# A change to a kernel

A Trainium2 kernel in raw Bass. Each change is traced through the code before it is run; then its result is given, and at the end why.

## The kernel

This version passes the check below. Parts that the changes do not touch are left out, as marked.

~~~python
from contextlib import ExitStack
import concourse.bass as bass
from concourse import mybir
P = 128
BATCH, SEQ, D, NSTATE = 4, 512, 256, 128
E, I, TOPK = 8, 512, 2
TOKENS = BATCH * SEQ
TILES = TOKENS // P
PB = SEQ // P
KD = D // P
KI = I // P
W3 = KD * I
W2 = 2 * W3
WSTEP = W2 + KI * D
MROW = 3 * D
# ... lines 16 to 18 left out
FIRST_TILES = 1
LATER_TILES = 3
FIRST_CAP = FIRST_TILES * P
# ... lines 22 to 28 stand in the diff
YRING = 6
F32 = mybir.dt.float32
BF16 = mybir.dt.bfloat16
F16 = mybir.dt.float16
I32 = mybir.dt.int32
U32 = mybir.dt.uint32
ALU = mybir.AluOpType
ACT = mybir.ActivationFunctionType
AX_X = mybir.AxisListType.X
C_ID = 0
C_UP = C_ID + P
C_IOTA = C_UP + P
C_TOK = C_IOTA + P
C_TIE = C_TOK + 2 * TILES
C_TRASH = C_TIE + E
# ... lines 44 to 61 stand in the diff
        def sb(name, cols, dt=F32):
            return ctx.enter_context(nc.sbuf_tensor(name, [P, cols], dt))
        def sem(name):
            return ctx.enter_context(nc.semaphore(name))
        first_dram = nc.dram_tensor("batch0_normalised_rows", (SEQ, D), F32, kind="Internal").ap()
        h2_dram = nc.dram_tensor("h2_gb_comb_rows", (TOKENS, HROW), F32, kind="Internal").ap()
        mod_dram = nc.dram_tensor("mod_rows", (BATCH, 3 * D), F32, kind="Internal").ap()
        w = sb("experts", E * WSTEP)
        x = sb("x", TILES * D)
        wmod = sb("wmod", 2 * KD * MROW)
        const = sb("const", C_END)
# ... lines 73 to 81 left out
        ga_d = sb("ga_d", WC)
# ... lines 83 to 91 stand in the diff
        minus_mean = [sb(f"minus_mean{n}", PB) for n in range(2)]
# ... lines 93 to 100 left out
        minus_half = sb("minus_half", PB)
# ... lines 102 to 108 stand in the diff
        stateT = sb("stateT", SEQ)
        R = PB * E
        TE = TILES * E
        NP = TOPK * TILES
        NB = TOPK * PB
        REST = BATCH - 1
        logit = sb("logit", BATCH * TOPK * R)
# ... lines 116 to 137 left out
        first_low = sb("first_gates_low", NB, F16)
        first_rest = sb("first_gates_rest", NB)
        first_gates = sb("first_gates", NB * 2 * E, F16)
# ... lines 141 to 144 left out
        key = sb("key", NP)
# ... lines 146 to 160 stand in the diff
        extra_of = sb("extra_of", E)
        extra_before = sb("extra_before", E * E)
        extra_first = sb("extra_first", E)
# ... lines 164 to 170 stand in the diff
        SLOTS = E + COLS
        empty = sb("empty", SLOTS)
# ... lines 173 to 179 stand in the diff
        assert MROW + ROWS_MOD * HROW <= BATCH * MROW and E * D <= ROWS_SHARED * HROW
        assert (ROWS_SHARED + ROWS_FREE) * HROW <= 2 * KD * MROW
        first_rows_of = [wmod[:, n * D:(n + 1) * D] for n in range(E)]
        later_rows_of = [mod_all[:, MROW + n * HROW:MROW + (n + 1) * HROW] for n in range(ROWS_MOD)] + \
            [wmod[:, (ROWS_SHARED + n) * HROW:(ROWS_SHARED + n + 1) * HROW] for n in range(ROWS_FREE)] + \
            [wmod[:, n * HROW:(n + 1) * HROW] for n in range(ROWS_SHARED)]
        first_gb = mod_all[:, 2 * D:MROW]
        WIDE = LATER_TILES * P
        rowsT = [work[:, 0:KD * WIDE], hT[:, 0:KD * WIDE]]
        silu = [stateT[:, 0:I], first_hot[:, :].bitcast(F32)[:, 0:I]]
        actT_first = [work[:, KD * P:KD * P + I], hT[:, KD * P:KD * P + I]]
        actT_later = [x[:, 0:KI * WIDE], x[:, KI * WIDE:2 * KI * WIDE]]
# ... lines 192 to 205 stand in the diff
        xhatT_ps = bank[0:2]
        state_ps = bank[2]
        attn_ps = bank[3:5]
        c_ga_ps = bank[0:2]
        row_a_ps = bank[5:7]
        row_b_ps = bank[5:7]
        h2T_ps = bank[5:7]
        logit_ps = bank[7][:, 0:R]
        first_rank_ps = bank[7][:, 0:R + E]
        first_tab_ps = bank[7][:, 0:E]
        first_gate_ps = bank[7][:, 0:2 * E]
        rank_ps = bank[7][:, 0:TE + E]
        tab_ps = bank[7][:, 0:COLS]
        col_a_ps = bank[7]
        col_b_ps = bank[7]
        warm_ps = bank[0]
        up1_ps = [bank[0], bank[3]]
# ... lines 223 to 229 stand in the diff
        x_second_loaded = sem("x_batch1_loaded")
# ... lines 231 to 235 left out
        w_loaded = [sem(f"expert{e}_weights_loaded") for e in range(E)]
# ... lines 237 to 297 left out
        tab_ready = sem("slot_table_psum_ready")
# ... lines 299 to 304 stand in the diff
        up1_ready = sem("up1_psum_ready")
# ... lines 306 to 332 stand in the diff
                return ap[b * SEQ:(b + n) * SEQ, :].rearrange("(j p) d -> p j d", p=P)
            def tiles(t, b, n):
                return t[:, b * PB * D:(b + n) * PB * D].rearrange("p (j d) -> p j d", d=D)
            def load_expert(e):
                cut = e * WSTEP + W2
                for c0, c1 in ((e * WSTEP, cut), (cut, (e + 1) * WSTEP)):
                    sp.dma_start(w[:, c0:c1], w_in[:, c0:c1]).then_inc(w_loaded[e], 16)
            def by_tile(t):
                return t.rearrange("p (j d) -> p j d", d=D)
            def store_x1(b):
                sp.wait_ge(x1_ready, 2 * b + 2)
                sp.dma_start(x_rows(out, b, 1), tiles(x, b, 1)).then_inc(x1_stored if b else first_x1_stored, 16)
            def store_h2(b):
                sp.wait_ge(h2_ready, b + 1)
                sp.dma_start(h2_dram[b * SEQ:(b + 1) * SEQ, 0:D].rearrange("(j p) d -> p j d", p=P),
                             by_tile(xhat2[b])).then_inc(h2_stored[b], 16)
            def store_combine(b0, b1, done):
                sp.dma_start(h2_dram[b0 * SEQ:b1 * SEQ, 2 * D:HROW].rearrange("(j p) e -> p j e", p=P),
                             combine[:, b0 * R:b1 * R].rearrange("p (j e) -> p j e", e=E)).then_inc(done, 16)
            half = KD * MROW
            sp.dma_start(cond[:, :], cond_in).then_inc(cond_loaded, 16)
            sp.dma_start(tiles(x, 0, 1), x_rows(x_in, 0, 1)).then_inc(x_first_loaded, 16)
            sp.dma_start(wmod[:, 0:half], wmod_in[:, 0:half]).then_inc(wmod_a_loaded, 16)
            sp.dma_start(const[:, :], const_in).then_inc(const_loaded, 16)
# ... lines 357 to 361 left out
            sp.dma_start(tiles(x, 1, 1), x_rows(x_in, 1, 1)).then_inc(x_second_loaded, 16)
            sp.dma_start(tiles(x, 2, 2), x_rows(x_in, 2, 2)).then_inc(x_rest_loaded, 16)
# ... lines 364 to 372 left out
            sp.dma_start(first_dram.rearrange("(j p) d -> p j d", p=P), by_tile(xhat2[0])).then_inc(first_rows_stored, 16)
# ... lines 374 to 396 left out
        def _(pool):
# ... lines 398 to 401 left out
            def power1(b):
                pool.wait_ge(var_ready, b + 1)
                pool.tensor_tensor(rstd[b % 2][:, :], var_eps[b % 2][:, :], minus_half[:, :], ALU.pow).then_inc(rstd_ready, 1)
                if b >= 2:
                    pool.wait_ge(rstd_ready, b + 1)
                    pool.tensor_tensor(shift[b % 2][:, :], minus_mean[b % 2][:, :], rstd[b % 2][:, :], ALU.mult)\
                        .then_inc(shift_ready, 1)
            def power2(b):
# ... lines 410 to 413 left out
                pool.wait_ge(rstd2_ready, b + 1)
# ... lines 415 to 421 stand in the diff
                    to, source = rows_of_tile(s), h2_dram
                    shared = s - E - ROWS_MOD - ROWS_FREE
                    if s >= E + RING:
# ... lines 425 to 441 stand in the diff
            power2(0)
# ... lines 443 to 447 left out
            for s in range(4):
                fetch(s)
# ... lines 450 to 455 left out
            for u in plan:
                if u.number == E - 3:
                    pool.wait_ge(from_ready, 1)
                    pool.wait_ge(gb_stored, 16 * BATCH)
                    pool.wait_ge(first_comb_stored, 16)
# ... lines 461 to 498 stand in the diff
            act.activation(cond_silu[:, :], cond[:, :], ACT.Silu).then_inc(cond_done, 1)
# ... lines 500 to 534 left out
            act.activation(mod_row[0:BATCH, 2 * D:3 * D], row_a_ps[1][0:BATCH, 0:D], ACT.Copy).then_inc(row_a_done, 1)
# ... lines 536 to 542 left out
            def copy_c_ga(n):
                act.wait_ge(c_ga_ps_ready, n + 1)
                act.activation(c_ga[:, n * 512:(n + 1) * 512], c_ga_ps[n][:, :], ACT.Copy).then_inc(c_ga_ready, 1)
# ... lines 546 to 572 left out
            def copy_rowsT(u):
                act.wait_ge(rowsT_ps_ready, u.number + 1)
                if u.number < E:
                    for k in range(KD):
                        c = k * BATCH
                        last = act.activation(rowsT[u.number % 2][:, k * P:(k + 1) * P],
                                              rowsT_ps[0][:, k * P:(k + 1) * P], ACT.Identity,
# ... lines 580 to 585 stand in the diff
                        .then_inc(rowsT_ready, 1)
            def silu_step(st, width):
                act.wait_ge(up1_ready, st + 1)
                if st >= 2:
                    act.wait_ge(act_ready, st - 1)
                act.activation(silu[st % 2][:, 0:width], up1_ps[st % 2][:, 0:width], ACT.Silu).then_inc(silu_ready, 1)
            copy_rowsT(plan[0])
            normalize2(BATCH - 1)
            for u in plan:
                for st in u.steps:
                    silu_step(st, u.width * u.blocks)
                    if st == u.steps[0] and u.number + 1 < UNITS:
                        copy_rowsT(plan[u.number + 1])
                if u.number == 0:
# ... lines 600 to 622 stand in the diff
                if b < 2:
# ... lines 624 to 626 left out
                for k in range(KD):
                    for q in range(PB):
                        last = pe.transpose(xhatT_ps[k][:, q * P:(q + 1) * P],
                                            xhat[:, q * D + k * P:q * D + (k + 1) * P], ident)
                    last.then_inc(xhatT_ready, 1)
            def mod_rows(ps, half):
                for n, (col0, width) in enumerate(((0, 512), (512, 256))):
                    for k in range(KD):
                        c0 = (half * KD + k) * MROW + col0
# ... lines 636 to 648 left out
            def state_in(b):
                for k in range(KD):
                    pe.wait_ge(hT_ready, KD * b + k + 1)
                    last = pe.matmul(state_ps[:, :], bT[:, k * NSTATE:(k + 1) * NSTATE], hT[:, k * SEQ:(k + 1) * SEQ],
                                     start=(k == 0), stop=(k == KD - 1))
                last.then_inc(state_ps_ready, 1)
            def attn(b, half):
                if half == 0:
                    pe.wait_ge(diag_ready, b + 1)
                    pe.wait_ge(c_ga_ready, b // 2 + 1)
                    pe.wait_ge(state_ready, b + 1)
                if b:
                    pe.wait_ge(x1_ready, 2 * b - 1 + half)
                for q in (2 * half, 2 * half + 1):
                    o = attn_ps[q // 2]
                    c0 = (q % 2) * D
                    pe.matmul(o[:, c0:c0 + D], stateT[:, q * P:(q + 1) * P], c_ga[:, b * D:(b + 1) * D],
                              start=True, stop=False)
                    for k in range(KD):
                        last = pe.matmul(o[:, c0 + k * P:c0 + (k + 1) * P], hT[:, k * SEQ + q * P:k * SEQ + (q + 1) * P],
                                         diag[:, b * D + k * P:b * D + (k + 1) * P], start=False, stop=(k == KD - 1))
                    if q % 2:
                        last.then_inc(attn_ready, 1)
# ... lines 672 to 678 left out
            def logits(b):
                pe.wait_ge(h2T_ready, KD * (b + 1))
                if b == 1:
                    pe.wait_ge(first_to_ready, 1)
                if b == 2:
                    pe.wait_ge(first_gate_read, 1)
                if b:
                    pe.wait_ge(logits_out, b)
                for q in range(PB):
                    for k in range(KD):
                        last = pe.matmul(logit_ps[:, q * E:(q + 1) * E],
                                         h2T[:, k * SEQ + q * P:k * SEQ + (q + 1) * P], gw[:, k * E:(k + 1) * E],
                                         start=(k == 0), stop=(k == KD - 1))
                last.then_inc(logits_ready, 1)
# ... lines 693 to 746 left out
            state_in(1)
            attn(1, 0)
            transpose_xhat2(0)
# ... lines 750 to 759 stand in the diff
            state_in(3)
            logits(1)
            attn(3, 0)
            transpose_xhat2(2)
            first_gate_table()
            def transpose_rows(u):
                if u.number >= 1:
                    pe.wait_ge(rowsT_ready, u.number)
                if u.number == E:
                    pe.wait_ge(to_ready, 1)
# ... lines 770 to 781 stand in the diff
                if st >= 2:
                    pe.wait_ge(free, st - 1)
# ... lines 784 to 791 stand in the diff
            def down(u):
                pe.wait_ge(act_ready, u.steps[-1] + 1)
                for t, s in enumerate(u.tiles):
# ... lines 795 to 803 stand in the diff
                pe.wait_ge(logits_out, BATCH)
# ... lines 805 to 810 left out
            def later_table():
                pe.wait_ge(rank_read, 1)
                pe.wait_ge(col_hot_ready, 1)
                for n in range(NP):
                    if n % NB == 0:
                        pe.wait_ge(lo_hot_ready, n // NB + 1)
                    last = pe.matmul(tab_ps, lo_hot[:, n * P:(n + 1) * P], col_hot[:, n * COLS:(n + 1) * COLS],
                                     start=(n == 0), stop=(n == NP - 1))
                last.then_inc(tab_ready, 1)
# ... lines 820 to 845 stand in the diff
                if u.number == 5:
                    later_table()
# ... lines 848 to 903 stand in the diff
            def link(ins):
                ins.then_inc(dve_done, 1)
                steps[0] += 1
                dve.wait_ge(dve_done, steps[0])
            def x_tile(b, q):
                return x[:, (b * PB + q) * D:(b * PB + q + 1) * D]
            def moments(st, mv):
# ... lines 911 to 913 left out
            def statistics(b):
# ... lines 915 to 921 left out
                dve.tensor_scalar(var_eps[b % 2][:, :], mv[:, 1:2 * PB:2], EPS, None, ALU.add).then_inc(var_ready, 1)
# ... lines 923 to 931 left out
            def residual(b, halves=(0, 1)):
                for g in halves:
                    dve.wait_ge(attn_ready, 2 * b + g + 1)
                    xs = x[:, (b * PB + 2 * g) * D:(b * PB + 2 * g + 2) * D]
                    dve.tensor_tensor(xs, attn_ps[g][:, :], xs, ALU.add).then_inc(x1_ready, 1)
# ... lines 937 to 946 left out
                dve.tensor_scalar(var_eps2[:, :], mean_var2[:, 1:2 * PB:2], EPS, None, ALU.add).then_inc(var2_ready, 1)
# ... lines 948 to 954 left out
            def choice(t, b, c):
                if b == 0:
                    return t[:, c * R:(c + 1) * R]
                at = TOPK * R + c * REST * R + (b - 1) * R
# ... lines 959 to 963 left out
            def by_expert(ap):
                return ap.rearrange("p (n e) -> p n e", e=E)
            def best_of(t, b):
                return t[:, b * R:(b + 1) * R].rearrange("p (q e) -> p e q", e=E)[:, 0:TOPK, :]
            def choose(b):
                dve.wait_ge(logits_ready, b + 1)
                link(dve.tensor_copy(score(b, 0), logit_ps))
                for q in range(PB):
                    c0 = b * R + q * E
# ... lines 973 to 975 left out
                for q in range(PB):
                    c0 = b * R + q * E
                    last = dve.max_index(best_at[:, c0:c0 + E], best[:, c0:c0 + E], score(b, 0)[:, q * E:(q + 1) * E])
                link(last)
                c0, per = (0, PB) if b == 0 else (NB + (b - 1) * PB, REST * PB)
# ... lines 981 to 989 left out
            def distances(g):
# ... lines 991 to 999 left out
                dve.tensor_tensor(each(below[:, 0:n]), tops, each(scores), ALU.subtract).then_inc(below_ready, 1)
# ... lines 1001 to 1013 left out
            def combine_weights(g):
# ... lines 1015 to 1018 left out
                c0 = R if g else 0
# ... lines 1020 to 1046 left out
            def rows_from(c0, c1, ps, done):
                dve.tensor_scalar(row_from[:, c0:c1], ps, -1.0, 0.0, ALU.add, ALU.max).then_inc(done, 1)
            def rows_to(c0, c1, ps, done):
# ... lines 1050 to 1052 left out
                dve.scalar_tensor_tensor(row_to[:, c0:c1], token1[:, c0:c1], -1.0, empty[:, c0:c1], ALU.add, ALU.add)\
                    .then_inc(done, 1)
            def first_gate_rows():
                dve.wait_ge(first_gate_ps_ready, 1)
                link(dve.tensor_copy(first_gate[:, :], first_gate_ps[:, 0:E]))
                dve.scalar_tensor_tensor(first_gate[:, :], first_gate_ps[:, E:2 * E], 1.0 / 2048.0, first_gate[:, :],
                                         ALU.mult, ALU.add).then_inc(first_gate_read, 1)
            def modulate_rows(b):
# ... lines 1061 to 1066 left out
                t = xhat2[b].rearrange("p (j d) -> p j d", d=D)
                link(dve.tensor_tensor(t, t, row(1), ALU.mult))
                dve.tensor_tensor(t, t, row(0), ALU.add).then_inc(h2_ready, 1)
            def extra_counts():
# ... lines 1071 to 1079 stand in the diff
                link(dve.tensor_scalar(key_base[:, :], extra_first[:, :], 32.0, float(P), ALU.mult, ALU.add))
                link(dve.tensor_tensor(key_base[:, :], key_base[:, :], first_count[:, :], ALU.subtract))
            def later_keys():
                link(dve.tensor_tensor(by_expert(rank_key[:, :]), by_expert(rank_ps[:, 0:TE]),
                                       key_base[:, :].unsqueeze(1).to_broadcast((P, TILES, E)), ALU.add))
                for g in range(2):
                    nb = REST if g else 1
                    base = rank_key[:, (R if g else 0):(BATCH * R if g else R)]
                    last = dve.tensor_tensor(group(slot_pick, g).rearrange("p (c r) -> p c r", c=TOPK),
                                             group(pick, g).rearrange("p (c r) -> p c r", c=TOPK),
                                             base.unsqueeze(1).to_broadcast((P, TOPK, nb * R)), ALU.mult)
                link(last)
# ... lines 1092 to 1109 stand in the diff
                dve.wait_ge(h2T_ready, KD * BATCH)
                dve.wait_ge(logits_ready, BATCH)
                dve.tensor_tensor(col_hot.rearrange("p (n s) -> p n s", s=COLS),
                                  iota_h[:, E:E + COLS].unsqueeze(1).to_broadcast((P, NP, COLS)),
                                  col[:, :].unsqueeze(2).to_broadcast((P, NP, COLS)), ALU.is_equal)\
                    .then_inc(col_hot_ready, 1)
            def slot_hots(b):
                for n in range(b * NB, (b + 1) * NB):
                    j = n % PB if n < NB else PB + (n - NB) % (REST * PB)
                    last = dve.tensor_scalar(lo_hot[:, n * P:(n + 1) * P], iota_h[:, :], lo_f[:, n:n + 1],
                                             const[:, C_TOK + j:C_TOK + j + 1], ALU.is_equal, ALU.mult)
# ... lines 1121 to 1124 left out
                rows_to(E, SLOTS, tab_ps, to_ready)
# ... lines 1126 to 1139 stand in the diff
                dve.wait_ge(up3_ready, st + 1)
# ... lines 1141 to 1151 stand in the diff
                    if s < E:
                        gate_y(s, first_gate[:, s:s + 1], first_gb)
                    else:
                        r = rows_of_tile(s)
                        gate_y(s, r[:, 2 * D + u.expert:2 * D + u.expert + 1], r[:, D:2 * D])
# ... lines 1157 to 1172 left out
            dve.tensor_tensor(ga_d[:, :].rearrange("p (k b) -> p k b", b=BATCH),
                              ga.rearrange("p (k b) -> p k b", b=BATCH),
                              dT[:, :].unsqueeze(2).to_broadcast((P, KD, BATCH)), ALU.mult).then_inc(ga_d_ready, 1)
# ... lines 1176 to 1248 left out
            first_unit(plan[5])
            later_rows()
            first_unit(plan[6])
            extra_tables()
            first_unit(plan[7])
            for s in range(PB):
# ... lines 1255 to 1282 stand in the diff
    from concourse.bass_utils import run_bass_kernel_spmd
# ... lines 1284 to 1291 left out
    const = np.zeros((P, C_END), np.float32)
# ... lines 1293 to 1295 left out
    const[:, C_TOK:C_TOK + 2 * TILES] = 1 + np.arange(P)[:, None] + P * np.tile(np.arange(TILES), 2)
# ... lines 1297 to 1316 left out
~~~

## The check

Each version is built for the chip and then run in the instruction-level simulator with its race detector on. The run must end, and the outputs must be finite and agree with the reference within bounds. A version can fail by a data race, a semaphore race, a deadlock, NaN or inf, wrong values, a read of memory that it has not written, or a refusal by the build. The simulator fills memory that was never written with NaN and refuses most reads of bytes that still belong to an earlier tile. The race detector takes semaphore waits and drains, with what follows from them, as order. Queue order serves between TensorE's matmuls and transposes, except in the row-tile case below; on another engine it does not order a compute instruction's write after an earlier compute instruction's read, whatever the distance. It also counts as data races, when nothing orders them, two engines on one PSUM bank and 32-partition quadrant, reads included; two matmuls from different row tiles of one tiling mode into one bank and quadrant; and two Pool instructions in which different Q7 cores both read or both write the same 16 partitions, the cores being counted from each operand's start partition. A wait on an engine's compute instruction covers its earlier compute instructions. Most reads of SBUF or PSUM bytes last written under another tensor's name are refused, padding included.

## Change 1, to the kernel above

~~~diff
--- before.py
+++ after.py
@@ -22,7 +22,9 @@
 STATIC = E * (FIRST_TILES + LATER_TILES)
 LATER = E * LATER_TILES
 EXTRA = 4
-EXTRA_MAX = (TOPK * TOKENS - TOPK * FIRST_CAP) // P - TOPK * LATER_TILES
+PACKED = 64
+PACKED_AFTER = (E - 5, E - 4, E - 3, E - 2)
+EXTRA_MAX = (TOPK * TOKENS - TOPK * FIRST_CAP - TOPK * LATER_TILES * P) // PACKED
 COLS = LATER + EXTRA_MAX
 HROW = 2 * D + E
 RING = 9
@@ -44,18 +46,30 @@
 C_BEFORE = C_TRASH + 1
 C_END = C_BEFORE + E * E
 class Unit:
-    def __init__(self, number, expert, tiles, blocks, first_step):
-        self.number, self.expert, self.tiles, self.blocks = number, expert, tiles, blocks
-        self.width = len(tiles) * P
+    def __init__(self, number, expert, tiles, columns, blocks, first_step):
+        self.number, self.expert, self.tiles, self.columns, self.blocks = number, expert, tiles, columns, blocks
+        self.slots = PACKED if expert is None else P
+        self.width = len(tiles) * self.slots
         self.steps = range(first_step, first_step + KI // blocks)
+        self.packed = columns[0] - STATIC if expert is None else None
 def units():
-    made, tile, step = [], 0, 0
-    for count, blocks in ((FIRST_TILES, KI), (LATER_TILES, 1)):
-        for e in range(E):
-            made.append(Unit(len(made), e, range(tile, tile + count), blocks, step))
-            tile += count
-            step += KI // blocks
-    return made
+    made = []
+    def add(expert, columns, blocks):
+        tile = made[-1].tiles[-1] + 1 if made else 0
+        step = made[-1].steps[-1] + 1 if made else 0
+        made.append(Unit(len(made), expert, range(tile, tile + len(columns)), columns, blocks, step))
+    for e in range(E):
+        add(e, [e], KI)
+    packed = STATIC
+    for e in range(E):
+        add(e, [E + q * E + e for q in range(LATER_TILES)], 1)
+        if e in PACKED_AFTER:
+            add(None, [packed], KI)
+            packed += 1
+    always = len(made)
+    for n in range(EXTRA, EXTRA_MAX):
+        add(None, [STATIC + n], KI)
+    return made[:always], made[always:]
 def build(nc, x_in, bT_in, c_in, dT_in, gw_in, w_in, cond_in, wmod_in, const_in, out):
     ctx = ExitStack()
     with ctx:
@@ -83,9 +97,9 @@
         mod_row = sb("mod_row", 2 * MROW)
         row_tmp = sb("row_tmp", 2 * D)
         mod_all = sb("mod_all", BATCH * 3 * D)
-        attn_w = sb("attn_w", 2 * BATCH * D)
+        attn_w = sb("attn_w", 2 * BATCH * D + PB * D)
         c_ga = attn_w[:, 0:BATCH * D]
-        diag = attn_w[:, BATCH * D:]
+        diag = attn_w[:, BATCH * D:2 * BATCH * D]
         stats = sb("stats", PB * 6)
         mean_var = [sb(f"mean_var{n}", PB * 2) for n in range(2)]
         var_eps = [sb(f"var_eps{n}", PB) for n in range(2)]
@@ -102,7 +116,7 @@
         work = sb("work", 4 * PB * D)
         xhat = work[:, 0:PB * D]
         xhat2_late = sb("xhat2_late", 2 * PB * D)
-        xhat2 = [work[:, PB * D:2 * PB * D], sb("xhat2_odd", PB * D), xhat2_late[:, 0:PB * D], xhat2_late[:, PB * D:]]
+        xhat2 = [work[:, PB * D:2 * PB * D], attn_w[:, 2 * BATCH * D:], xhat2_late[:, 0:PB * D], xhat2_late[:, PB * D:]]
         hT = work[:, 2 * PB * D:3 * PB * D]
         h2T = work[:, 3 * PB * D:4 * PB * D]
         c_scaled = xhat2[0]
@@ -146,15 +160,19 @@
         key_i = sb("key_i", NP, I32)
         lo_i = sb("lo_i", NP, I32)
         tile_i = sb("tile_i", NP, I32)
+        half_i = sb("half_i", NP, I32)
+        upper_i = sb("upper_i", NP, I32)
         extra_i = sb("extra_i", NP, I32)
         lo_f = sb("lo_f", NP)
         tile_f = sb("tile_f", NP)
+        half_f = sb("half_f", NP)
+        upper_f = sb("upper_f", NP)
         extra_f = sb("extra_f", NP)
         col_static = sb("col_static", NP)
         col_extra = sb("col_extra", NP)
         col = sb("col", NP, F16)
         lo_hot = attn_w[:, :].bitcast(F16)[:, 0:NP * P]
-        col_hot = h2T.bitcast(F16)[:, 0:NP * COLS]
+        col_hot = work[:, 4 * PB * D - NP * COLS // 2:].bitcast(F16)
         cnt_i = sb("cnt_i", E, I32)
         left = sb("left", E)
         tiles_i = sb("tiles_i", E, I32)
@@ -164,7 +182,7 @@
         extra_end = sb("extra_end", E)
         past = sb("past", EXTRA_MAX * E)
         extra_expert = sb("extra_expert", EXTRA_MAX)
-        extra_off = sb("extra_off", EXTRA_MAX, I32)
+        extra_rows = sb("extra_rows", EXTRA_MAX, U32)
         extra_gate = sb("extra_gate", EXTRA_MAX, I32)
         extra_used = sb("extra_used", 1, I32)
         warm_in = sb("warm_in", 512, BF16)
@@ -173,7 +191,9 @@
         token1 = sb("token1", SLOTS)
         row_from = sb("row_from", SLOTS, U32)
         row_to = sb("row_to", SLOTS, U32)
-        plan = units()
+        plan, more = units()
+        every = plan + more
+        assert len(PACKED_AFTER) == EXTRA
         ROWS_MOD = 4
         ROWS_FREE = 1
         ROWS_SHARED = RING - ROWS_MOD - ROWS_FREE
@@ -192,14 +212,14 @@
         first_y = [x[:, n * D:(n + 1) * D] for n in range(PB)] + \
             [x[:, (TILES - PB + n) * D:(TILES - PB + n + 1) * D] for n in range(PB)]
         later_y = [xhat2_late[:, n * D:(n + 1) * D] for n in range(YRING)]
-        act_ = xhat2[1][:, 0:I]
         assert KD * P + I <= KD * WIDE and 2 * KI * WIDE <= (TILES - PB) * D
         def actT(unit):
-            return (actT_first if unit.number < E else actT_later)[unit.number % 2]
+            return (actT_first if unit.blocks == KI else actT_later)[unit.number % 2]
         def rows_of_tile(s):
             return first_rows_of[s] if s < E else later_rows_of[(s - E) % RING]
         def y_of_tile(s):
             return first_y[s] if s < E else later_y[(s - E) % YRING]
+        staged = attn_w[:, 0:WSTEP]
         ident = const[:, C_ID:C_ID + P]
         iota = const[:, C_IOTA:C_IOTA + P]
         bank = [ctx.enter_context(nc.psum_tensor(f"bank{n}", [P, 512], F32)) for n in range(8)]
@@ -223,7 +243,6 @@
         up3_ps = [bank[1], bank[4]]
         rowsT_ps = [bank[2], bank[7]]
         y_ps = [bank[5], bank[6]]
-        actT_ps = bank[7]
         const_loaded = sem("const_loaded")
         cond_loaded = sem("cond_loaded")
         x_first_loaded = sem("x_batch0_loaded")
@@ -299,6 +318,7 @@
         from_ready = sem("rows_to_fetch_ready")
         to_ready = sem("rows_to_add_to_ready")
         table_ready = sem("extra_tile_tables_ready")
+        stage_loaded = sem("packed_weights_staged")
         rows_loaded = [sem(f"rows_gathered{n}") for n in range(RING)]
         rowsT_ps_ready = sem("rowsT_psum_ready")
         rowsT_ready = sem("rowsT_ready")
@@ -306,27 +326,26 @@
         up3_ready = sem("up3_psum_ready")
         silu_ready = sem("silu_ready")
         act_ready = sem("act_ready")
-        actT_ps_ready = sem("actT_psum_ready")
-        actT_ready = sem("actT_ready")
         y_ready = sem("y_psum_ready")
         y_gated_ready = sem("y_gated_ready")
         y_added = [sem(f"y_added_to_output{n}") for n in range(YRING)]
         block = ctx.enter_context(nc.Block())
-        STEPS = plan[-1].steps[-1] + 1
         UNITS = len(plan)
-        ALL = STATIC + EXTRA_MAX
-        ALWAYS = STATIC + EXTRA
         def extra_tiles_used(engine):
             return engine.value_load(extra_used[0:1, 0:1], min_val=0, max_val=EXTRA_MAX)
-        def extra_step(s):
-            return STEPS + s - STATIC
-        def extra_unit(s):
-            return UNITS + s - STATIC
-        def slot_column(s):
-            if s < E or s >= STATIC:
-                return s
-            e, q = divmod(s - E, LATER_TILES)
-            return E + q * E + e
+        def tiles_before(u):
+            return every[u.number - 2].tiles[-1] + 1 if u.number >= 2 else 0
+        def fetched_at(u):
+            if u.number < E - 3:
+                return []
+            if u.number < E:
+                t = every[E + u.number - (E - 3)].tiles
+                return list(t)
+            done = max(every[E + 2].tiles[-1], u.tiles[0] + RING - 2 if u.number == E else
+                       every[u.number - 1].tiles[0] + RING - 1)
+            return [s for s in range(done + 1, u.tiles[0] + RING) if s <= plan[-1].tiles[-1]]
+        column_of = {s: c for u in every for s, c in zip(u.tiles, u.columns)}
+        slots_of = {s: u.slots for u in every for s in u.tiles}
         @block.sync
         def _(sp):
             def x_rows(ap, b, n):
@@ -415,7 +434,8 @@
                 pool.tensor_tensor(shift2[:, :], minus_mean2[:, :], rstd2[:, :], ALU.mult).then_inc(shift2_ready, 1)
             def fetch(s):
                 h = s % RING
-                c = slot_column(s)
+                c = column_of[s]
+                n = slots_of[s]
                 if s < E:
                     to, source = first_rows_of[s], first_dram
                 else:
@@ -425,17 +445,26 @@
                         pool.wait_ge(y_gated_ready, s - RING + 1)
                     elif shared >= 0:
                         pool.wait_ge(rowsT_ps_ready, ((shared + 1) * HROW - 1) // D + 1 if shared < ROWS_SHARED - 1 else E)
-                pool.indirect_dma_start(to, None, source,
-                                        bass.IndirectOffsetOnAxis(ap=row_from[:, c:c + 1], axis=0))\
+                pool.indirect_dma_start(to[0:n, :], None, source,
+                                        bass.IndirectOffsetOnAxis(ap=row_from[0:n, c:c + 1], axis=0))\
                     .then_inc(rows_loaded[h], 16)
+            def stage(u):
+                before = [v for v in every if v.expert is None and v.number < u.number]
+                pool.wait_ge(table_ready, 1)
+                if before:
+                    pool.wait_ge(y_gated_ready, before[-1].tiles[0] + 1)
+                pool.indirect_dma_start(staged, None, w_in.rearrange("p (e c) -> (p e) c", e=E),
+                                        bass.IndirectOffsetOnAxis(ap=extra_rows[:, u.packed:u.packed + 1], axis=0))\
+                    .then_inc(stage_loaded, 16)
             def landed(s):
                 if s >= 0:
                     pool.wait_ge(y_added[s % YRING], 16 * (s // YRING + 1))
             def add_back(s):
                 pool.wait_ge(y_gated_ready, s + 1)
-                c = slot_column(s)
-                pool.indirect_dma_start(out, bass.IndirectOffsetOnAxis(ap=row_to[:, c:c + 1], axis=0),
-                                        y_of_tile(s), None, compute_op=ALU.add)\
+                c = column_of[s]
+                n = slots_of[s]
+                pool.indirect_dma_start(out, bass.IndirectOffsetOnAxis(ap=row_to[0:n, c:c + 1], axis=0),
+                                        y_of_tile(s)[0:n, :], None, compute_op=ALU.add)\
                     .then_inc(y_added[s % YRING], 16)
             power1(0)
             power1(1)
@@ -461,38 +490,32 @@
                     pool.wait_ge(comb_stored, 16)
                     for b in range(BATCH):
                         pool.wait_ge(h2_stored[b], 16)
-                ahead = 3 if u.number < E else 2
-                if u.number >= E - 3 and u.number != E and u.number + ahead < UNITS:
-                    for s in plan[u.number + ahead].tiles:
-                        fetch(s)
+                for s in fetched_at(u):
+                    fetch(s)
+                if u is not plan[-1] and plan[u.number + 1].expert is None:
+                    stage(plan[u.number + 1])
                 if u.number == E:
                     pool.wait_ge(x1_stored, 16 * REST)
                     pool.wait_ge(to_ready, 1)
-                if u.number == UNITS - 1:
-                    for s in range(STATIC, ALWAYS):
-                        fetch(s)
                 if u.number:
                     for s in plan[u.number - 1].tiles:
                         landed(s)
                 for s in u.tiles:
                     add_back(s)
-            for s in plan[-1].tiles:
-                landed(s)
-            for s in range(STATIC, ALWAYS):
-                if s > STATIC:
-                    landed(s - 1)
-                add_back(s)
             pool.wait_ge(table_ready, 1)
             used = extra_tiles_used(pool)
             with pool.If(used > EXTRA):
-                fetch(ALWAYS)
-                for s in range(ALWAYS, ALL):
-                    if s + 1 < ALL:
-                        fetch(s + 1)
-                    landed(s - 1)
-                    add_back(s)
-                landed(ALL - 1)
-            landed(ALWAYS - 1)
+                fetch(more[0].tiles[0])
+                for u in more:
+                    stage(u)
+                    if u is not more[-1]:
+                        fetch(u.tiles[0] + 1)
+                    for s in every[u.number - 1].tiles:
+                        landed(s)
+                    add_back(u.tiles[0])
+                landed(more[-1].tiles[0])
+            for s in plan[-1].tiles:
+                landed(s)
         @block.scalar
         def _(act):
             act.wait_ge(cond_loaded, 16)
@@ -580,6 +603,9 @@
                                               bias=mod_col[:, 3 * WC + c:3 * WC + c + 1],
                                               scale=mod_col[:, 4 * WC + c:4 * WC + c + 1])
                     last.then_inc(rowsT_ready, 1)
+                elif u.expert is None:
+                    act.activation(rowsT[u.number % 2][:, 0:KD * PACKED], rowsT_ps[0][:, 0:KD * PACKED], ACT.Copy)\
+                        .then_inc(rowsT_ready, 1)
                 else:
                     act.activation(rowsT[u.number % 2][:, 0:u.width], rowsT_ps[0][:, 0:u.width], ACT.Copy)
                     act.activation(rowsT[u.number % 2][:, u.width:2 * u.width], rowsT_ps[1][:, 0:u.width], ACT.Copy)\
@@ -600,23 +626,13 @@
                     modulate2(BATCH - 1)
                 if u.number == 1:
                     exponentials(1)
-            def copy_extra_rowsT(s):
-                act.wait_ge(rowsT_ps_ready, extra_unit(s) + 1)
-                act.activation(rowsT[s % 2][:, 0:KD * P], rowsT_ps[0][:, 0:KD * P], ACT.Copy).then_inc(rowsT_ready, 1)
-            def extra(s, more):
-                silu_step(extra_step(s), I)
-                if more:
-                    copy_extra_rowsT(s + 1)
-                act.wait_ge(actT_ps_ready, s - STATIC + 1)
-                act.activation(actT_first[0], actT_ps[:, :], ACT.Copy).then_inc(actT_ready, 1)
-            copy_extra_rowsT(STATIC)
-            for s in range(STATIC, ALWAYS):
-                extra(s, s + 1 < ALWAYS)
             used = extra_tiles_used(act)
             with act.If(used > EXTRA):
-                copy_extra_rowsT(ALWAYS)
-                for s in range(ALWAYS, ALL):
-                    extra(s, s + 1 < ALL)
+                copy_rowsT(more[0])
+                for u in more:
+                    silu_step(u.steps[0], u.width * u.blocks)
+                    if u is not more[-1]:
+                        copy_rowsT(every[u.number + 1])
         @block.tensor
         def _(pe):
             def transpose_xhat(b):
@@ -750,10 +766,10 @@
             attn(1, 1)
             logits(0)
             transpose_xhat(2)
+            state_in(2)
             first_ranks()
-            state_in(2)
+            attn(2, 0)
             first_table()
-            attn(2, 0)
             attn(2, 1)
             transpose_xhat(3)
             transpose_xhat2(1)
@@ -770,12 +786,15 @@
                 for t, s in enumerate(u.tiles):
                     pe.wait_ge(rows_loaded[s % RING], 16 * (s // RING + 1))
                     for k in range(KD):
-                        if u.number < E:
-                            to = rowsT_ps[0][:, k * P:(k + 1) * P]
+                        n = u.slots
+                        if u.blocks == KI:
+                            to = rowsT_ps[0][:, k * n:(k + 1) * n]
                         else:
                             to = rowsT_ps[k][:, t * P:(t + 1) * P]
-                        last = pe.transpose(to, rows_of_tile(s)[:, k * P:(k + 1) * P], ident)
+                        last = pe.transpose(to, rows_of_tile(s)[0:n, k * P:(k + 1) * P], ident[0:n, 0:n])
                 last.then_inc(rowsT_ps_ready, 1)
+            def weights(u):
+                return staged if u.expert is None else w[:, u.expert * WSTEP:(u.expert + 1) * WSTEP]
             def up(u, st, m):
                 ps, done = (up3_ps, up3_ready) if m else (up1_ps, up1_ready)
                 free = act_ready if m else silu_ready
@@ -784,8 +803,8 @@
                 first = (st - u.steps[0]) * u.blocks
                 for n in range(u.blocks):
                     for k in range(KD):
-                        c0 = u.expert * WSTEP + m + k * I + (first + n) * P
-                        last = pe.matmul(ps[st % 2][:, n * u.width:(n + 1) * u.width], w[:, c0:c0 + P],
+                        c0 = m + k * I + (first + n) * P
+                        last = pe.matmul(ps[st % 2][:, n * u.width:(n + 1) * u.width], weights(u)[:, c0:c0 + P],
                                          rowsT[u.number % 2][:, k * u.width:(k + 1) * u.width],
                                          start=(k == 0), stop=(k == KD - 1))
                 last.then_inc(done, 1)
@@ -795,9 +814,9 @@
                     if s >= 2:
                         pe.wait_ge(y_gated_ready, s - 1)
                     for k in range(KI):
-                        c0 = u.expert * WSTEP + W2 + k * D
-                        last = pe.matmul(y_ps[s % 2][:, 0:D], actT(u)[:, k * u.width + t * P:k * u.width + (t + 1) * P],
-                                         w[:, c0:c0 + D], start=(k == 0), stop=(k == KI - 1))
+                        c0 = k * u.width + t * u.slots
+                        last = pe.matmul(y_ps[s % 2][0:u.slots, 0:D], actT(u)[:, c0:c0 + u.slots],
+                                         weights(u)[:, W2 + k * D:W2 + (k + 1) * D], start=(k == 0), stop=(k == KI - 1))
                     last.then_inc(y_ready, 1)
             def later_ranks():
                 pe.wait_ge(both_ready, BATCH)
@@ -820,26 +839,27 @@
             transpose_rows(plan[0])
             attn(3, 1)
             logits(2)
-            for u in plan:
+            def unit(u, ahead):
+                following = every[u.number + 1] if u is not plan[-1] and u is not more[-1] else None
                 pe.wait_ge(rowsT_ready, u.number + 1)
                 if u.number < E:
                     pe.wait_ge(w_loaded[u.expert], 32)
+                if u.expert is None:
+                    pe.wait_ge(stage_loaded, 16 * (u.packed + 1))
                 if u.number == 1:
                     pe.wait_ge(x1_ready, 2 * BATCH)
                 up(u, u.steps[0], 0)
-                if len(u.steps) > 1:
+                if len(u.steps) > 1 or u.number == 0:
                     up(u, u.steps[0], W3)
-                if u.number == 0:
-                    up(u, u.steps[0], W3)
-                else:
-                    if u.number == 1:
-                        logits(BATCH - 1)
-                    down(plan[u.number - 1])
-                if u.number + 1 < UNITS:
-                    transpose_rows(plan[u.number + 1])
+                if u.number == 1:
+                    logits(BATCH - 1)
+                if ahead:
+                    down(ahead)
+                if following:
+                    transpose_rows(following)
                 if u.number == 0:
                     transpose_xhat2(BATCH - 1)
-                if 0 < u.number < E:
+                elif len(u.steps) == 1:
                     up(u, u.steps[0], W3)
                 if u.number == 1:
                     later_ranks()
@@ -848,56 +868,15 @@
                 for st in u.steps[1:]:
                     up(u, st, 0)
                     up(u, st, W3)
-            def transpose_extra_rows(s):
-                pe.wait_ge(rowsT_ready, extra_unit(s))
-                pe.wait_ge(rows_loaded[s % RING], 16 * (s // RING + 1))
-                for k in range(KD):
-                    last = pe.transpose(rowsT_ps[0][:, k * P:(k + 1) * P], rows_of_tile(s)[:, k * P:(k + 1) * P], ident)
-                last.then_inc(rowsT_ps_ready, 1)
-            def weight_column(s):
-                return pe.value_load(extra_off[0:1, s - STATIC:s - STATIC + 1], min_val=0, max_val=(E - 1) * WSTEP)
-            def extra_up(s, off):
-                st = extra_step(s)
-                pe.wait_ge(rowsT_ready, extra_unit(s) + 1)
-                for m, ps, done, free in ((0, up1_ps, up1_ready, silu_ready), (W3, up3_ps, up3_ready, act_ready)):
-                    pe.wait_ge(free, st - 1)
-                    for k in range(KD):
-                        last = pe.matmul(ps[st % 2][:, :], rowsT[s % 2][:, k * P:(k + 1) * P],
-                                         w[:, bass.ds(off + m + k * I, I)], start=(k == 0), stop=(k == KD - 1))
-                    last.then_inc(done, 1)
-            def transpose_act(s):
-                pe.wait_ge(act_ready, extra_step(s) + 1)
-                for k in range(KI):
-                    last = pe.transpose(actT_ps[:, k * P:(k + 1) * P], act_[:, k * P:(k + 1) * P], ident)
-                last.then_inc(actT_ps_ready, 1)
-            def extra_down(s, off):
-                pe.wait_ge(actT_ready, s - STATIC + 1)
-                pe.wait_ge(y_gated_ready, s - 1)
-                for k in range(KI):
-                    last = pe.matmul(y_ps[s % 2][:, 0:D], actT_first[0][:, k * P:(k + 1) * P],
-                                     w[:, bass.ds(off + W2 + k * D, D)], start=(k == 0), stop=(k == KI - 1))
-                last.then_inc(y_ready, 1)
-            def extra_tiles(first, end):
-                off = weight_column(first)
-                for s in range(first, end):
-                    extra_up(s, off)
-                    if s > first:
-                        extra_down(s - 1, before)
-                    if s + 1 < end:
-                        transpose_extra_rows(s + 1)
-                    transpose_act(s)
-                    before = off
-                    if s + 1 < end:
-                        off = weight_column(s + 1)
-                extra_down(end - 1, before)
-            pe.wait_ge(table_ready, 1)
-            transpose_extra_rows(STATIC)
+            for u in plan:
+                unit(u, plan[u.number - 1] if u.number else None)
             down(plan[-1])
-            extra_tiles(STATIC, ALWAYS)
             used = extra_tiles_used(pe)
             with pe.If(used > EXTRA):
-                transpose_extra_rows(ALWAYS)
-                extra_tiles(ALWAYS, ALL)
+                transpose_rows(more[0])
+                for u in more:
+                    unit(u, every[u.number - 1] if u is not more[0] else None)
+                down(more[-1])
         @block.vector
         def _(dve):
             steps = [0]
@@ -1071,9 +1050,9 @@
                 totals = rank_ps[:, TE:TE + E]
                 dve.wait_ge(rank_ready, 1)
                 link(dve.tensor_tensor(left[:, :], totals, first_count[:, :], ALU.subtract))
-                link(dve.tensor_scalar(cnt_i[:, :], left[:, :], float(P - 1), None, ALU.add))
-                link(dve.tensor_scalar(tiles_i[:, :], cnt_i[:, :], 7, None, ALU.arith_shift_right))
-                link(dve.tensor_scalar(extra_of[:, :], tiles_i[:, :], -float(LATER_TILES), 0.0, ALU.add, ALU.max))
+                link(dve.tensor_scalar(cnt_i[:, :], left[:, :], float(PACKED - 1), None, ALU.add))
+                link(dve.tensor_scalar(tiles_i[:, :], cnt_i[:, :], 6, None, ALU.arith_shift_right))
+                link(dve.tensor_scalar(extra_of[:, :], tiles_i[:, :], -float(LATER_TILES * P // PACKED), 0.0, ALU.add, ALU.max))
                 link(dve.tensor_tensor(by_expert(extra_before[:, :]), extra_of[:, :].unsqueeze(1).to_broadcast((P, E, E)),
                                        by_expert(const[:, C_BEFORE:C_BEFORE + E * E]), ALU.mult))
                 link(dve.tensor_reduce(extra_first[:, :], by_expert(extra_before[:, :]), AX_X, ALU.add))
@@ -1092,18 +1071,25 @@
                 dve.tensor_reduce(key[:, :], by_expert(slot_pick[:, :]), AX_X, ALU.add).then_inc(rank_read, 1)
                 dve.wait_ge(rank_read, 1)
             def later_columns():
+                halves = 2 * (LATER_TILES + 1)
                 link(dve.tensor_copy(key_i[:, :], key[:, :]))
+                dve.tensor_scalar(half_i[:, :], key_i[:, :], 6, 63, ALU.arith_shift_right, ALU.bitwise_and)
+                dve.tensor_scalar(upper_i[:, :], key_i[:, :], PACKED, None, ALU.bitwise_and)
                 dve.tensor_scalar(lo_i[:, :], key_i[:, :], P - 1, None, ALU.bitwise_and)
                 dve.tensor_scalar(tile_i[:, :], key_i[:, :], 7, 31, ALU.arith_shift_right, ALU.bitwise_and)
                 link(dve.tensor_scalar(extra_i[:, :], key_i[:, :], 12, None, ALU.arith_shift_right))
+                dve.tensor_copy(half_f[:, :], half_i[:, :])
+                dve.tensor_copy(upper_f[:, :], upper_i[:, :])
                 dve.tensor_copy(lo_f[:, :], lo_i[:, :])
                 dve.tensor_copy(tile_f[:, :], tile_i[:, :])
                 link(dve.tensor_copy(extra_f[:, :], extra_i[:, :]))
                 dve.scalar_tensor_tensor(col_static[:, :], tile_f[:, :], float(E), chosen[:, :], ALU.mult, ALU.add)
-                link(dve.scalar_tensor_tensor(col_extra[:, :], extra_f[:, :], float(LATER + E - LATER_TILES - 1),
-                                              tile_f[:, :], ALU.add, ALU.add))
+                dve.scalar_tensor_tensor(upper_f[:, :], half_f[:, :], float(halves), upper_f[:, :], ALU.is_ge, ALU.mult)
+                link(dve.scalar_tensor_tensor(col_extra[:, :], extra_f[:, :], float(LATER + E - halves),
+                                              half_f[:, :], ALU.add, ALU.add))
+                dve.tensor_tensor(lo_f[:, :], lo_f[:, :], upper_f[:, :], ALU.subtract)
                 link(dve.tensor_tensor(col_extra[:, :], col_extra[:, :], col_static[:, :], ALU.subtract))
-                link(dve.scalar_tensor_tensor(col_extra[:, :], tile_f[:, :], float(LATER_TILES + 1), col_extra[:, :],
+                link(dve.scalar_tensor_tensor(col_extra[:, :], half_f[:, :], float(halves), col_extra[:, :],
                                               ALU.is_ge, ALU.mult))
                 link(dve.tensor_tensor(col[:, :], col_static[:, :], col_extra[:, :], ALU.add))
             def column_hots():
@@ -1126,14 +1112,15 @@
             def extra_tables():
                 link(dve.tensor_scalar(extra_end[:, :], extra_first[:, :], 1.0 / P, None, ALU.mult))
                 link(dve.tensor_tensor(extra_end[:, :], extra_end[:, :], extra_of[:, :], ALU.add))
-                link(dve.tensor_tensor(by_expert(past[0:1, :]),
-                                       iota[0:1, 0:EXTRA_MAX].unsqueeze(2).to_broadcast((1, EXTRA_MAX, E)),
-                                       extra_end[0:1, :].unsqueeze(1).to_broadcast((1, EXTRA_MAX, E)), ALU.is_ge))
-                link(dve.tensor_reduce(extra_expert[0:1, :], by_expert(past[0:1, :]), AX_X, ALU.add))
-                link(dve.tensor_scalar(extra_expert[0:1, :], extra_expert[0:1, :], float(E - 1), None, ALU.min))
+                link(dve.tensor_tensor(by_expert(past[:, :]),
+                                       iota[:, 0:EXTRA_MAX].unsqueeze(2).to_broadcast((P, EXTRA_MAX, E)),
+                                       extra_end[:, :].unsqueeze(1).to_broadcast((P, EXTRA_MAX, E)), ALU.is_ge))
+                link(dve.tensor_reduce(extra_expert[:, :], by_expert(past[:, :]), AX_X, ALU.add))
+                link(dve.tensor_scalar(extra_expert[:, :], extra_expert[:, :], float(E - 1), -float(E), ALU.min, ALU.add))
                 dve.tensor_copy(extra_used[0:1, :], extra_end[0:1, E - 1:E])
-                dve.tensor_scalar(extra_off[0:1, :], extra_expert[0:1, :], float(WSTEP), None, ALU.mult)
-                dve.tensor_scalar(extra_gate[0:1, :], extra_expert[0:1, :], float(2 * D), None, ALU.add)\
+                dve.scalar_tensor_tensor(extra_rows[:, :], const[:, C_TOK:C_TOK + 1].to_broadcast((P, EXTRA_MAX)), float(E),
+                                         extra_expert[:, :], ALU.mult, ALU.add)
+                dve.tensor_scalar(extra_gate[0:1, :], extra_expert[0:1, :], float(2 * D + E), None, ALU.add)\
                     .then_inc(table_ready, 1)
             def act_step(st, width, to, last_reader):
                 dve.wait_ge(silu_ready, st + 1)
@@ -1141,11 +1128,11 @@
                 if last_reader:
                     dve.wait_ge(y_ready, last_reader)
                 dve.tensor_tensor(to, silu[st % 2][:, 0:width], up3_ps[st % 2][:, 0:width], ALU.mult).then_inc(act_ready, 1)
-            def gate_y(s, gate_col, gb_row):
+            def gate_y(s, gate_col, gb_row, n=P):
                 dve.wait_ge(y_ready, s + 1)
                 if s >= YRING:
                     dve.wait_ge(y_added[s % YRING], 16 * (s // YRING))
-                dve.scalar_tensor_tensor(y_of_tile(s), y_ps[s % 2][:, 0:D], gate_col, gb_row,
+                dve.scalar_tensor_tensor(y_of_tile(s)[0:n, :], y_ps[s % 2][0:n, 0:D], gate_col, gb_row,
                                          ALU.mult, ALU.mult).then_inc(y_gated_ready, 1)
             def gate_unit(u):
                 for s in u.tiles:
@@ -1255,28 +1242,28 @@
                 dve.wait_ge(y_added[s], 16)
             for b in range(1, BATCH):
                 dve.wait_ge(h2_stored[b], 16)
+            def gate_any(u):
+                if u.expert is not None:
+                    gate_unit(u)
+                    return
+                at = dve.value_load(extra_gate[0:1, u.packed:u.packed + 1], min_val=2 * D, max_val=HROW - 1)
+                r = rows_of_tile(u.tiles[0])
+                gate_y(u.tiles[0], r[0:PACKED, bass.ds(at, 1)], r[0:PACKED, D:2 * D], PACKED)
+            def later_unit(u, gated):
+                for st in u.steps:
+                    n = u.width * u.blocks
+                    c0 = (st - u.steps[0]) * n
+                    act_step(st, n, actT(u)[:, c0:c0 + n], tiles_before(u))
+                    if st == u.steps[0] and gated:
+                        gate_any(gated)
             for u in plan[E:]:
-                for st in u.steps:
-                    c0 = (st - u.steps[0]) * u.width
-                    act_step(st, u.width, actT(u)[:, c0:c0 + u.width], u.tiles[0] - LATER_TILES if u.number >= E + 2 else 0)
-                    if st == u.steps[0]:
-                        gate_unit(plan[u.number - 1])
-            def extra(first, end):
-                for s in range(first, end):
-                    dve.wait_ge(actT_ps_ready, s - STATIC)
-                    act_step(extra_step(s), I, act_, 0)
-                    if s > first:
-                        gate_extra(s - 1)
-                gate_extra(end - 1)
-            def gate_extra(s):
-                n = s - STATIC
-                at = dve.value_load(extra_gate[0:1, n:n + 1], min_val=2 * D, max_val=HROW - 1)
-                gate_y(s, rows_of_tile(s)[:, bass.ds(at, 1)], rows_of_tile(s)[:, D:2 * D])
-            gate_unit(plan[-1])
-            extra(STATIC, ALWAYS)
+                later_unit(u, plan[u.number - 1])
+            gate_any(plan[-1])
             used = extra_tiles_used(dve)
             with dve.If(used > EXTRA):
-                extra(ALWAYS, ALL)
+                for u in more:
+                    later_unit(u, every[u.number - 1] if u is not more[0] else None)
+                gate_any(more[-1])
 def kernel(**inputs):
     import numpy as np
     import concourse.bacc as bacc
~~~

### Trace

1. Hunks in order.
- Constants: `PACKED = 64`, `EXTRA_MAX` becomes (4096-256-768)/64 = 48, `COLS` = 24+48 = 72.
- `Unit`/`units()`: packed units (expert None, 64 slots) after experts 3 to 6, plus a `more` list.
- `attn_w` grows to 3072 columns, and `xhat2[1]` is its last 1024.
- `col_hot` moves to the end of `work`. New half/upper tensors, and `extra_rows` (U32).
- `plan, more`, `actT` by `blocks`, `staged = attn_w[:, 0:WSTEP]`. `actT_ps` and its semaphores go; `stage_loaded` comes.
- Helpers `tiles_before`, `fetched_at`, `column_of`, `slots_of`.
- Pool: 64-row fetch and add, `stage`, new tail. ACT: packed copy, new tail.
- PE: `first_ranks`/`state_in(2)` and `first_table`/`attn(2, 0)` swapped, generic `unit`, new tail.
- DVE: 64-slot counts, column arithmetic, tables on 128 partitions, `gate_any`, `later_unit`.

2. Units by hand.
- Numbers 0-7 hold tiles 0-7.
- Units 8,9,10,11 hold 8-10, 11-13, 14-16, 17-19. Packed 12 holds 20, 13 holds 21-23, packed 14 holds 24, 15 holds 25-27, packed 16 holds 28, 17 holds 29-31, packed 18 holds 32, 19 holds 33-35.
- `more` is units 20-63, tiles 36-79. Columns end at 32+47 = 79, and `SLOTS` = 80, so indices fit.

3. Does `staged` fit, and what does it overwrite? `WSTEP` = 2048+1024 = 3072, exactly the width of `attn_w`. It covers `c_ga`, `diag`, `lo_hot` (4096 halves = 2048 words) and `xhat2[1]`. `stage` has `pool.wait_ge(table_ready, 1)`. DVE raises that in `extra_tables`, after `later_rows()`, whose `rows_to(E, SLOTS, tab_ps, to_ready)` consumes the table built from `lo_hot`. The store of `xhat2[1]` is covered by `pool.wait_ge(h2_stored[b], 16)`. The attention reads precede that table on PE. All bytes keep the name `attn_w`. Closed.

4. `col_hot` takes NP*COLS/2 = 1152 words, `work[2944:4096]`: all of `h2T` plus `hT[896:1024]`. The last reader of that hT piece is `attn(3, 1)`, issued before `logits(3)`; `dve.wait_ge(logits_ready, BATCH)` covers it. `rowsT[1]` and `actT_first[1]` end at 2048+768 = 2816. No overlap.

5. Work buffers of packed units. Unit 12 uses `rowsT[0][:, 0:128]` and the part `work[256:512]` of `actT_first[0]`. Unit 10 used `rowsT[0]` up to 768, but its up matmuls precede those of 12 on PE, and the activation waits for `up3_ready` of 12. Unit 14 overwrites `work[256:512]` only after `tiles_before(14)` = 21, so tile 20's down has completed. Units 13 to 19 odd use `rowsT[1]` and `actT_later[1]`; unit 15 waits `y_ready` 24, after tile 23. In `more`, parity alternates with the same wait. Closed.

6. Are all rows fetched once? `fetched_at`: 5 gives 8-10, 6 gives 11-13, 7 gives 14-16, 8 gives none, 9 gives 17-19, 10 gives 20-22, 11 gives 23-25, 12 gives 26-28, 13 gives 29, 14 gives 30-32, 15 gives 33, 16 gives 34-35. Complete. Fetch 23 at 11 waits y_gated 15, which DVE reaches in unit 11. Fetch 32 at 14 waits 24, reached in unit 14. PE needs tiles 29-31 inside unit 16, issued at 13 and 14. Ring reuse follows the gating of s-9, and `rows_loaded` has one DMA in flight per slot.

7. Staging in the static plan. `stage(12)` is issued at Pool unit 11 before `add_back(17)`. `stage(14)` at unit 13 waits y_gated 21, that is tile 20, whose down runs in PE `unit(13)`. Unit 13 needs no stage, so this proceeds. `stage(16)` waits 25 and `stage(18)` waits 29, each likewise freed by a static unit between. No cycle.

8. The same test in `more`. PE `unit(21, every[20])` meets `pe.wait_ge(stage_loaded, 16 * (u.packed + 1))` = 96 before `down(ahead)`. Pool `stage(21)` waits `y_gated_ready` 37, which is tile 36. That gating needs `down(20)`, which stands after the wait for 96. DVE also gates 20 only after the first act step of 21. A closed cycle: with `used > EXTRA` the run hangs. With `used` at most 4 the branch is skipped.

9. Is the branch taken? `used` is the sum over experts of max(ceil(left/64)-6, 0). Mean load is 4096/8 = 512, against 128+384 static slots. About half the experts may exceed by a little, one packed tile each for an excess up to 64. The inputs are not printed, so the branch stays undecided; a constant of 4 always-run tiles suits data of up to four.

10. Index arithmetic. Keys start at 128 after the first tile, so static halves are 2-7 and `halves` = 8. Half 8 gives `col_extra` = extra+32-8+8... with `LATER + E - halves` = 24, the sum is 32 plus the packed tiles of the experts before: correct. `upper_f` subtracts 64 only where half ≥ 8, so lo is 0-63. The mask 63 holds up to half 63, above the largest, 31. `upper_f`, `half_f` and `lo_f` are each written before a `link` that precedes their reader. `col` up to 79 is exact in fp16.

11. Tables. `extra_rows` = (1+p)*8 + expert-8 = 8p+expert, matching `(p e) c`. `extra_gate` adds 2D+E to expert-E. Both right. DVE's value_load follows table_ready through Pool, stage_loaded, PE and silu_ready. ACT and PE read `extra_used` behind the same chain.

12. Shapes. The packed transpose reads [64,128] with `ident[0:64, 0:64]` into [128,64], all from row 0. Down writes `y_ps[0:64]`, and `gate_y` reads 64. Up writes four 64-column pieces, silu width 256. `rowsT_ps` reuse waits `rowsT_ready`. All start at partition 0, with no row-tile clash.

13. Adds to `out`: each unit waits `landed` for the previous unit's tiles, so a token in two experts is ordered. The final `landed` of unit 19 stands after the If, and `y_added` only grows.

14. PE swaps: `state_in(2)` needs only hT, whose buffer was released by `attn(1, 1)`. `attn(2, 0)` now precedes `first_table`; it needs `x1_ready` 3 and `state_ready` 3. The DVE order is in lines left out; a wait there for the first table ahead of that work would lock, and that cannot be settled here.

15. Space: `xhat2_odd` pays for the attn_w growth. The rest grows by about 2 KiB, and the total cannot be formed.

16. Weighing: the static path traces clean. Its riskiest access, the overwrite of `attn_w` by `stage`, is closed by `pool.wait_ge(table_ready, 1)` and, between stages, by the y_gated wait. The rival is the hang of step 8, certain only if more than four packed tiles are used. The forecast is a pass on inputs that need at most four, with deadlock as the chief alternative.

Verdict before the run: it passes the check (chance of passing: 64 in 100).

### Result

The version deadlocked.

~~~text
DeadlockException: Deadlock detected!
simulate(): machine quiescent with 23 timeline(s) still parked — deadlock:
  Core 0: DVE waits for PE, PE waits for DVE.
  The program has branches, so an instruction said to be still to come may never run.
  Core 0: DVE is stuck at I-4711 (EventSemaphore, just before kernel.py:1130): up3_psum_ready (Sem198) is 24 and must be >= 25. PE I-2484 (Matmult, kernel.py:807) would add 1, but comes 18 instructions after I-2462, where PE is stuck; 63 more instructions would add to it.
  Core 0: PE is stuck at I-2462 (Matmult, kernel.py:818): y_gated_ready (Sem202) is 17 and must be >= 18. DVE I-4715 (TensorScalarPtr, kernel.py:1135) would add 1, but comes 3 instructions after I-4711, where DVE is stuck; 62 more instructions would add to it.
  Core 0: SP is stuck at I-5891 (EventSemaphore, jus
~~~

## Trying a fix

DVE waits in `act_step` for `up3_ready` 25. Units 0-7 take steps 0-7 and units 8-11 steps 8-23, so this is step 24, packed unit 12. PE stands in `down(plan[11])`: for tile 19 it needs `y_gated_ready` 18, the gating of tile 17, which DVE does only after step 24. The change gives packed units one step, and `elif len(u.steps) == 1:` puts their `W3` products after `down(ahead)`. One tile ahead tolerates that; three tiles over two `y_ps` banks do not. SP's line is cut. A repair must issue every packed unit's `W3` before the down. The cycle of step 8 is separate: down and gating of each `more` unit must come before the next unit's staging is awaited.

~~~diff
--- before.py
+++ after.py
@@ -850,5 +850,5 @@
                     pe.wait_ge(x1_ready, 2 * BATCH)
                 up(u, u.steps[0], 0)
-                if len(u.steps) > 1 or u.number == 0:
+                if u.number >= E or u.number == 0:
                     up(u, u.steps[0], W3)
                 if u.number == 1:
@@ -860,5 +860,5 @@
                 if u.number == 0:
                     transpose_xhat2(BATCH - 1)
-                elif len(u.steps) == 1:
+                elif u.number < E:
                     up(u, u.steps[0], W3)
                 if u.number == 1:
@@ -876,6 +876,6 @@
                 transpose_rows(more[0])
                 for u in more:
-                    unit(u, every[u.number - 1] if u is not more[0] else None)
-                down(more[-1])
+                    unit(u, None)
+                    down(u)
         @block.vector
         def _(dve):
@@ -1263,6 +1263,6 @@
             with dve.If(used > EXTRA):
                 for u in more:
-                    later_unit(u, every[u.number - 1] if u is not more[0] else None)
-                gate_any(more[-1])
+                    later_unit(u, None)
+                    gate_any(u)
 def kernel(**inputs):
     import numpy as np
~~~

With both products of step 24 issued first, DVE can finish it and gate tile 17 while PE is in `down(plan[11])`; units 14, 16 and 18 follow the same order. In `more`, each tile is gated before the next weights are awaited. Semaphore counts and space stay unchanged. The risk is what the hang hid: races on `staged`, the 64-row transposes, or wrong packed columns. Those traced clean, so a pass is more likely. Chance of passing: 77 in 100.

The patched version passed the check.

The pass confirms that issuing `W3` first breaks the static ring, though the patched version was not run on a chip. It does not show that the `more` branch ran, so the two hunks inside that branch are unproven. "A repair must issue every packed unit's `W3` before the down" is too strong: gating the predecessor before a packed unit's act step would also serve. The fault is cured; in `more` the down and gating of a unit now precede the next unit's products, while the next unit's rows are still transposed ahead.

## Why change 1 failed

A wait for a free buffer is sound only if the engine that frees it needs, before it does so, nothing queued behind that wait; with two `y_ps` banks, the down of tile `s` waits for the gating of tile `s - 2`. Before the change, three-tile units were followed by four-step units, whose `W3` half preceded `down`, or by the extras, which came after `down(plan[-1])`. A chip would hang too: the Trainium skill (Debugging Trainium Hangs) lists unsatisfiable waits as a cause.

The trace in hindsight. Step 7 closed with "No cycle" after following only the waits of `stage`, and step 16 called the static path clean. Neither ran `down(plan[11])` inside `unit(12)`, although step 2 had listed tiles 17 to 19 for unit 11. Putting them into `pe.wait_ge(y_gated_ready, s - 1)` gives 16, 17, 18, and DVE's order in `later_unit` shows that 18 is out of reach. One-tile predecessors escape, because their single `down` waits only for an earlier unit's tile.

Step 8 found a second deadlock, and its numbers recount correctly. This version stops before it could be met. The forecast kept deadlock as the chief alternative because that branch depends on data; it is a different ring from the reported one. The patched version does not have it, because `unit(u, None)` with `down(u)`, and `gate_any(u)` on DVE, finish each unit first.

To carry over. When units of a new shape are inserted into a software pipeline, step each engine through every kind of join (old to new, new to old, new to new), using the predecessor's full tile count in every buffer-free wait, and check that the engine which frees the buffer does not first need work queued behind that wait.
